# A change to a kernel

A Trainium2 kernel in raw Bass. Each change is traced through the code before it is run; then its result is given, and at the end why.

## The inputs

The reference program's inputs, by name, type and shape:

~~~text
x: float32 [64, 64, 128]
ctx_1024: float32 [64, 64, 128]
mask_BxS2_bk0: bool [64, 64]
L0_attn_params: float32 [16, 36]
L0_attn_Wv: float32 [128, 128]
L0_attn_bv: float32 [128]
L0_attn_Wo: float32 [128, 128]
L0_attn_bo: float32 [128]
L0_xattn_W_Q: float32 [128, 1024]
L0_xattn_W_K: float32 [128, 1024]
L0_xattn_W_V: float32 [128, 1024]
L0_xattn_W_O: float32 [1024, 128]
L0_ffn_Wqkv: float32 [6, 128, 3072]
L0_ffn_q_scale: float32 [6, 64]
L0_ffn_k_scale: float32 [6, 64]
L0_ffn_Wo: float32 [6, 1024, 128]
L0_ffn_ln_g: float32 [6, 128]
L0_ffn_ln_b: float32 [6, 128]
L0_ffn_W1: float32 [6, 128, 682]
L0_ffn_b1: float32 [6, 682]
L0_ffn_W2: float32 [6, 341, 128]
L0_ffn_b2: float32 [6, 128]
~~~

## The kernel

This version passes the check below. Parts that the changes do not touch are left out, as marked.

~~~python
import math
import numpy as np
from contextlib import ExitStack
import concourse.bass as bass
from concourse import mybir
FP32, BF16, I32, U8 = mybir.dt.float32, mybir.dt.bfloat16, mybir.dt.int32, mybir.dt.uint8
ALU = mybir.AluOpType
ACT = mybir.ActivationFunctionType
AX = mybir.AxisListType
BATCH, SEQ, DIM = 64, 64, 128
TILES = BATCH * SEQ // 128
HEADS, PAIRS = 16, 8
HD = 64
# ... lines 14 to 25 left out
def at_least(eng, sem, value):
    if not isinstance(value, int) or value > 0:
        eng.wait_ge(sem, value)
# ... lines 29 to 34 left out
def build(nc, x, ctx_in, mask, params, wvT, bv, woT_a, bo, wq, wk, wv, wo_x, wqkv, q_scale, k_scale, wo,
          ln_gT, ln_bT, w1, b1T, w2, b2, c_ident, c_shift, c_causal, c_rot, c_heads8, out):
    es = ExitStack()
    with es:
        def sb(name, shape, dt=FP32):
            return es.enter_context(nc.sbuf_tensor(name, shape, dt))
        def sem(name):
            return es.enter_context(nc.semaphore(name))
# ... lines 43 to 48 left out
        m.X = sb("X", [128, TILES, DIM])
        m.Y = sb("Y", [128, TILES, DIM])
# ... lines 51 to 105 left out
        m.mx = sb("mx", [128, 16])
# ... lines 107 to 122 left out
        m.psum = es.enter_context(nc.psum_tensor("bank", [128, 4096], FP32))
        m.bank = [m.psum[:, n * 512:(n + 1) * 512] for n in range(8)]
# ... lines 125 to 167 left out
def late_loads(m):
# ... lines 169 to 175 left out
    half = HD // 2
    wide = m.k_scale.rearrange("l (a d) -> a l d", a=1)
    loads.append((m.scales[:, 0, :, :], wide.to_broadcast([128, DEPTH, HD])))
    for to, frm in ((0, half), (half, 0)):
        loads.append((m.scales[:, 1, :, to:to + half], wide[:, :, frm:frm + half].to_broadcast([128, DEPTH, half])))
    return loads
def query_loads(m):
    half, loads = HD // 2, []
    for a in range(2):
        for z in range(2):
            rows = slice(64 * a + z, 64 * a + 64, 2)
            own, other = slice(z * half, z * half + half), slice((1 - z) * half, (1 - z) * half + half)
# ... lines 188 to 191 left out
def setup(nc, sem, m):
# ... lines 193 to 195 left out
    first = [(m.ident[:, :], m.c_ident), (m.heads8[:, :], m.c_heads8), (m.wvT_sb[:, :], m.wvT), (m.woT_sb[:, :], m.woT_a),
# ... lines 197 to 218 left out
    def _(dve):
        dve.wait_ge(early, 16 * len(first))
# ... lines 221 to 235 left out
    def _(act):
        for dst, src in first:
# ... lines 238 to 262 left out
def self_attention(nc, sem, m):
    N = TILES
# ... lines 265 to 274 left out
    s.side, s.side_copied, s.v, s.v_copied = sem("self_side"), sem("self_side_copied"), sem("self_v"), sem("self_v_copied")
    s.scores, s.mx, s.less, s.probs = sem("self_scores"), sem("self_mx"), sem("self_less"), sem("self_probs")
# ... lines 277 to 303 left out
    def _(pe):
# ... lines 305 to 307 left out
        def head_outputs(t):
            if exists(t):
                pe.wait_ge(s.p_copied, 2 * t + 2)
                pe.wait_ge(s.v_copied, t + 1)
# ... lines 312 to 319 left out
        def scores(t):
            if exists(t):
                pe.wait_ge(s.side_copied, t + 1)
                pe.wait_ge(s.masked, t + 1)
                at_least(pe, s.less, t)
                for bb in range(2):
                    for g in range(4):
# ... lines 327 to 329 left out
                        if bb == 1:
                            last.then_inc(s.scores, 1)
        def outputs_turned(t):
            if exists(t):
                pe.wait_ge(s.normal, t + 1)
                pe.wait_ge(s.v_copied, min(t + 3, N))
# ... lines 336 to 352 left out
        def values(t):
            if exists(t):
                at_least(pe, s.o_copied, t - 2)
                at_least(pe, s.v_copied, t)
                cols = m.wvT_sb[:, :].rearrange("p (c e d) -> p e c d", e=2, d=SD)
                for bb in range(2):
                    for e in range(2):
                        last = mm(V_BANK[64 * e:64 * e + 64, bb * 64:bb * 64 + 64], m.xsT[:, t % 2, bb * 64:bb * 64 + 64],
                                  cols[:, e, :, :], start=True, stop=True)
                last.then_inc(s.v, 1)
# ... lines 363 to 370 left out
        for i in range(N + 3):
            head_outputs(i - 3)
            scores(i - 1)
# ... lines 374 to 378 left out
            values(i)
            out_projection(i - 3)
    @m.scalar.append
    def _(act):
        def copy(dst, src):
            return nc.scalar.activation(dst, src, ACT.Copy)
        def values_out(t):
            if exists(t):
                act.wait_ge(s.v, t + 1)
                copy(m.self_V[:, t % 4, :, :, 0:SD].rearrange("p b c d -> p (b c) d"),
                     V_BANK[:, 0:128].rearrange("p (n d) -> p n d", d=SD)).then_inc(s.v_copied, 1)
        def exponents(t):
            if exists(t):
                act.wait_ge(s.less, t + 1)
                nc.scalar.activation(m.P[:, t % 2, :], m.P[:, t % 2, :], ACT.Exp, scale=SD ** -0.5).then_inc(s.probs, 1)
# ... lines 394 to 420 left out
        for i in range(N + 3):
            values_out(i - 1)
            exponents(i - 2)
# ... lines 424 to 431 left out
    def _(dve):
# ... lines 433 to 461 left out
        def less_maximum(t):
            if exists(t):
                mx = m.mx[:, :].rearrange("p (g j) -> p g j", j=4)
                dve.wait_ge(s.scores, 4 * t + 4)
                nc.vector.tensor_reduce(mx, s_all, AX.X, ALU.max).then_inc(s.mx, 1)
                dve.wait_ge(s.mx, t + 1)
                tt(m.P[:, t % 2, :].rearrange("p (g j k) -> p g j k", j=4, k=SEQ), s_all,
                   mx.unsqueeze(3).to_broadcast([128, 4, 4, SEQ]), ALU.subtract).then_inc(s.less, 1)
# ... lines 470 to 484 left out
        for i in range(N + 5):
# ... lines 486 to 489 left out
            less_maximum(i - 1)
# ... lines 491 to 525 left out
def cross_attention(nc, sem, m):
    N = TILES
# ... lines 528 to 537 left out
    s.q, s.q_copied, s.k, s.k_copied = pair("q"), pair("q_copied"), pair("k"), pair("k_copied")
    s.v, s.v_copied = pair("v"), pair("v_copied")
    s.scores, s.mx, s.less, s.probs = sem("cross_scores"), pair("mx"), pair("less"), pair("probs")
# ... lines 541 to 556 left out
    def _(pe):
# ... lines 558 to 575 left out
        def queries(t, j):
            if exists(t):
# ... lines 578 to 580 left out
                if j == 0:
                    at_least(pe, s.v_copied[1], t)
# ... lines 583 to 587 left out
        def keys(t, j):
            if exists(t):
                at_least(pe, s.less[j], t)
# ... lines 591 to 604 left out
        def scores(t):
            if exists(t):
                for j in range(2):
                    pe.wait_ge(s.q_copied[j], t + 1)
                    pe.wait_ge(s.k_copied[j], t + 1)
                at_least(pe, s.less[0], t)
                at_least(pe, s.less[1], t)
                crossed = ((0, 0), (1, 1), (0, 1), (1, 0))
                for a, bb in crossed:
                    half, seq = slice(64 * a, 64 * a + 64), 2 * t + bb
                    row = m.maskb[half, seq * SEQ:(seq + 1) * SEQ]
                    mm(S_BANK[a][64 * bb:64 * bb + 64, :], m.identb[half, half],
                       row.unsqueeze(1).to_broadcast([64, PAIRS, SEQ]), start=True, stop=False)
                for hp in range(PAIRS):
                    for a, bb in crossed:
# ... lines 620 to 622 left out
                        if hp == PAIRS - 1 and (a, bb) in ((0, 1), (1, 0)):
                            last.then_inc(s.scores, 1)
        def head_outputs(t):
            if exists(t):
                for j in range(2):
                    pe.wait_ge(s.v_copied[j], t + 1)
# ... lines 629 to 639 left out
        def values(t, bb):
            if exists(t):
                cols = WV.rearrange("p (j e n) -> p e j n", e=2, n=128)
                for e in range(2):
                    last = mm(V_BANK[bb][64 * e:64 * e + 64, :], m.ctxT[:, t % 2, bb * 64:bb * 64 + 64],
                              cols[:, e, :, :], start=True, stop=True)
                last.then_inc(s.v[bb], 1)
        for i in range(N + 2):
# ... lines 648 to 655 left out
            scores(i)
            head_outputs(i - 1)
            values(i, 1)
            values(i, 0)
    @m.scalar.append
    def _(act):
# ... lines 662 to 671 left out
        def keys_out(t, j):
            if exists(t):
                act.wait_ge(s.k[j], t + 1)
                copy(m.kT[:, t % 2, j * 512:(j + 1) * 512], KT_BANK[j][:, :]).then_inc(s.k_copied[j], 1)
        def values_out(t, bb):
            if exists(t):
                act.wait_ge(s.v[bb], t + 1)
                copy(m.V[:, t % 2, bb * 512:(bb + 1) * 512], V_BANK[bb][:, :]).then_inc(s.v_copied[bb], 1)
        def exponents(t, a):
            if exists(t):
                act.wait_ge(s.less[a], t + 1)
                part = m.P[:, t % 2, a * 512:(a + 1) * 512]
                nc.scalar.activation(part, part, ACT.Exp, scale=HD ** -0.5).then_inc(s.probs[a], 1)
# ... lines 685 to 697 left out
        m.cross_tail = lambda: normalised(N - 1)
        for i in range(N + 3):
            outputs_out(i - 2, 0)
            exponents(i - 1, 0)
            values_out(i - 1, 1)
            values_out(i - 1, 0)
            inputs_out(i)
            queries_out(i, 0)
            keys_out(i, 0)
# ... lines 707 to 709 left out
            keys_out(i, 1)
# ... lines 711 to 714 left out
            exponents(i, 1)
# ... lines 716 to 719 left out
    def _(dve):
# ... lines 721 to 723 left out
        def less_maximum(t, a):
            if exists(t):
                mx = m.mx[:, 8 * a:8 * a + 8]
                dve.wait_ge(s.scores, 2 * t + 2)
                nc.vector.tensor_reduce(mx, by_head(S_BANK[a][:, :]), AX.X, ALU.max).then_inc(s.mx[a], 1)
                dve.wait_ge(s.mx[a], t + 1)
                tt(by_head(m.P[:, t % 2, a * 512:(a + 1) * 512]), by_head(S_BANK[a][:, :]),
                   mx.unsqueeze(2).to_broadcast([128, 8, SEQ]), ALU.subtract).then_inc(s.less[a], 1)
# ... lines 732 to 749 left out
        for i in range(N + 2):
# ... lines 751 to 753 left out
            less_maximum(i, 1)
            less_maximum(i, 0)
# ... lines 756 to 791 left out
QUERIES, KEYS = 0, 1
STORED = 4
LAST = 8
class Counted:
    def __init__(self, sem, order):
        self.sem, self.order = sem, order
    def upto(self, part, tiles):
        return len(self.order) * (tiles - 1) + self.order.index(part) + 1 if tiles > 0 else 0
def local(nc, sem, m):
    N = TILES * DEPTH
    b = m.bank
    QK_BANK = {(QUERIES, 0): 6, (QUERIES, 1): 5, (KEYS, 0): 7, (KEYS, 1): 1}
    TURNED_IN, TURNED_OUT = b[6], b[5]
    KT_BANK, V_BANK, LENGTHS = (b[2], b[4]), (b[2], b[5]), b[0]
    S_BANK, PV_BANK = (b[0], b[7]), (b[4], b[6])
    OUT, FF_BANK, FF_OUT = b[4], (b[2], b[1], b[3]), b[3]
    def counted(name, *order):
        return Counted(sem("local_" + name), order)
    four = ((QUERIES, 0), (QUERIES, 1), (KEYS, 0), (KEYS, 1))
# ... lines 811 to 817 stand in the diff
    s.q_lengths_turned, s.q_floor = sem("local_q_lengths_turned"), sem("local_q_floor")
# ... lines 819 to 826 stand in the diff
    s.o, s.o_copied, s.wo, s.y1 = sem("local_o"), counted("o_copied", 1, 0), sem("local_wo"), sem("local_y1")
    s.stats, s.var, s.shift = sem("local_stats"), sem("local_var"), sem("local_shift")
    s.xn, s.xn_turned, s.xn_copied = sem("local_xn"), sem("local_xn_turned"), sem("local_xn_copied")
    s.ff, s.gelu, s.h, s.w2, s.y = sem("local_ff"), sem("local_gelu"), sem("local_h"), sem("local_w2"), sem("local_y")
    s.final, s.stored = sem("local_final"), sem("local_stored")
    def exists(t):
        return 0 <= t < N
    def tile_of(buf, t):
        return buf[:, t % TILES, :]
    def layer(t):
        return t // TILES
    out = m.out.rearrange("(t b) s d -> (b s) t d", b=2)
    @m.sync.append
    def _(sp):
# ... lines 841 to 845 left out
        def layer_input(t):
            if exists(t):
                at_least(sp, s.x_turned, t - 1)
                at_least(sp, s.y, t - TILES + 1)
                shifted(m.ystat, s.ystat[t % 2], t, t % 2)
        def ff_input(t):
            if exists(t):
                sp.wait_ge(s.y1, t + 1)
                at_least(sp, s.xn, t - 2)
                shifted(m.ys, s.ys[t % 2], t, t % 3)
        def probs_moved(t):
            if exists(t):
                sp.wait_ge(s.p_turned.sem, s.p_turned.upto(0, t + 1))
                z, done = m.Z[:, t % 2, :, :, :], s.p_moved[t % 2]
                for bb in range(2):
                    first, second = slice(64 * bb, 64 * bb + 32), slice(64 * bb + 32, 64 * bb + 64)
                    sp.dma_start(z[first, :, 0, :], z[first, :, 1, :]).then_inc(done, 16)
                    sp.dma_start(z[first, :, 2, :], z[second, :, 1, :]).then_inc(done, 16)
        def store(n):
            if n > 0 and n % STORED == 0:
                part = slice(n - STORED, n)
                sp.wait_ge(s.final, n)
                sp.dma_start(out[:, part, :], m.X[:, part, :]).then_inc(s.stored, 16)
        def weights(i):
            l, n = i // TILES, i % TILES
            first = l * TILES
            if n == 6 and l > 0:
                sp.wait_ge(s.ff, 3 * first)
# ... lines 874 to 880 stand in the diff
                    load_output_weights(sp, m, l + 1, (l + 1) % 2)
                if n == 9:
# ... lines 883 to 898 stand in the diff
        mm = nc.tensor.matmul
        def turned(dst, src):
            return nc.tensor.transpose(dst, src, m.ident[:, :])
        def input_turned(t):
            if exists(t):
                pe.wait_ge(s.ystat[t % 2], 48 * (t // 2) + 48)
                at_least(pe, s.o_copied.sem, s.o_copied.upto(0, t - 4))
                turned(TURNED_IN[:, 0:128], m.ystat[:, t % 2, :]).then_inc(s.x_turned, 1)
        def ff_out(t):
            if exists(t):
                pe.wait_ge(s.h, 3 * (t + 1))
                pe.wait_ge(m.w_2, 48 * layer(t) + 48)
                w2 = m.W2[:, layer(t) % 2, :]
                for c, (_, rows) in enumerate(FF_CHUNKS):
                    n = rows + (c == 2)
                    last = mm(FF_OUT[:, 0:128], m.H[0:n, t % 2, c, :], w2[0:n, c * 128:(c + 1) * 128],
                              start=(c == 0), stop=(c == 2))
                last.then_inc(s.w2, 1)
        def queries(t, j):
            if exists(t):
# ... lines 919 to 921 left out
                else:
                    at_least(pe, s.v_copied.sem, s.v_copied.upto(1, t))
                for n in range(4):
                    at = j * 512 + n * 128
                    last = mm(b[QK_BANK[QUERIES, j]][:, n * 128:(n + 1) * 128], m.WQ[:, layer(t) % 2, at:at + 128],
                              m.xsT[:, t % 2, :], start=True, stop=True)
                last.then_inc(s.qk.sem, 1)
        def query_lengths(t):
            if exists(t):
                pe.wait_ge(s.squared.sem, s.squared.upto((QUERIES, 1), t + 1))
                at_least(pe, s.less.sem, s.less.upto(0, t - 1))
                for v in range(2):
                    for g in range(4):
                        at = (4 * v + g) * 128
                        last = mm(LENGTHS[32 * g:32 * g + 32, 0:128], m.in_head[:, v, :], m.sq[:, QUERIES, at:at + 128],
                                  start=(v == 0), stop=(v == 1))
                last.then_inc(s.q_lengths, 1)
# ... lines 939 to 942 left out
        def keys(t, half):
            if exists(t):
                if half == 0:
                    pe.wait_ge(m.w_in, 64 * layer(t) + 64)
                    if t == 0:
                        pe.wait_ge(m.cross_y1, TILES)
                    at_least(pe, s.less.sem, s.less.upto(1, t - 1))
                else:
                    at_least(pe, s.h, 3 * (t - 7))
                if t < 2:
                    at_least(pe, s.rotated.sem, s.rotated.upto((KEYS, half), t))
                cols = m.WA[:, layer(t) % 2, INNER:2 * INNER].rearrange("p (h z d) -> p z h d", z=2, d=32)
                mm(b[QK_BANK[KEYS, half]][:, :], m.xsT[:, t % 2, :], cols[:, half, :, :], start=True, stop=True)\
                    .then_inc(s.qk.sem, 1)
        def keys_turned(t, j):
            if exists(t):
                pe.wait_ge(s.k_scaled.sem, s.k_scaled.upto(j, t + 1))
                if j == 1:
                    at_least(pe, s.y1, t - 3)
                for n in range(4):
                    at = j * 512 + n * 128
                    last = turned(KT_BANK[j][:, n * 128:(n + 1) * 128], m.RK[:, 0, at:at + 128])
# ... lines 965 to 977 stand in the diff
            if exists(t):
                pe.wait_ge(s.q_added[t % 2], 32 * (t // 2) + 32)
                pe.wait_ge(s.k_copied.sem, s.k_copied.upto(0, t + 1))
                pe.wait_ge(s.q_floor, min(t + 2, N))
                pe.wait_ge(s.rotated.sem, s.rotated.upto((KEYS, 0), min(t + 2, N)))
                if t == N - 1:
                    pe.wait_ge(s.less.sem, s.less.upto(1, t))
                crossed = ((0, 0), (1, 1), (0, 1), (1, 0))
                for a, bb in crossed:
                    half = slice(64 * a, 64 * a + 64)
                    mm(S_BANK[a][64 * bb:64 * bb + 64, :], m.identb[half, half], m.causalb[half, :],
                       start=True, stop=False)
                for hp in range(PAIRS):
                    for a, bb in crossed:
                        head, at = slice(64 * a, 64 * a + 64), hp * 128 + bb * 64
                        last = mm(S_BANK[a][64 * bb:64 * bb + 64, hp * 64:(hp + 1) * 64], m.RQ[head, t % 2, 0, at:at + 64],
                                  m.kT[head, t % 2, at:at + 64], start=False, stop=hp == PAIRS - 1)
                        if hp == PAIRS - 1 and (a, bb) in ((0, 1), (1, 0)):
                            last.then_inc(s.scores, 1)
        def ff_in(t):
            if exists(t):
                pe.wait_ge(s.xn_copied, t + 1)
                pe.wait_ge(m.w_1, 16 * layer(t) + 16)
                pe.wait_ge(s.v_copied.sem, s.v_copied.upto(0, min(t + 8, N)))
                at_least(pe, s.y, t)
                if t == 0:
                    pe.wait_ge(s.rotated.sem, s.rotated.upto((KEYS, 1), 8))
                for c, (at, rows) in enumerate(FF_CHUNKS):
                    for side, off in ((0, FF), (1, 0)):
                        last = mm(FF_BANK[c][0:rows, side * 128:(side + 1) * 128], m.W1[:, off + at:off + at + rows],
                                  m.xnT[:, t % 2, :], start=True, stop=True)
                    last.then_inc(s.ff, 1)
# ... lines 1010 to 1016 stand in the diff
                for hp in range(PAIRS):
                    for bb, a in ((0, 0), (1, 1), (0, 1), (1, 0)):
                        rows, head, vals = slice(64 * bb, 64 * bb + 64), slice(64 * a, 64 * a + 64), (2 * hp + a) * 64
                        probs = m.Z[rows, t % 2, a, 0:3:2, hp * 32:hp * 32 + 32]
                        last = mm(PV_BANK[bb][head, hp * 64:hp * 64 + 64], m.V[rows, t % 4, vals:vals + 64], probs,
                                  start=True, stop=True)
                        if hp == PAIRS - 1 and (bb, a) in ((0, 1), (1, 0)):
                            last.then_inc(s.o, 1)
        def out_projection(t):
            if exists(t):
                pe.wait_ge(s.o_copied.sem, s.o_copied.upto(0, t + 1))
                pe.wait_ge(m.w_out, 16 * layer(t) + 16)
                wo = m.WO[:, layer(t) % 2, :]
                for c in range(PAIRS):
                    last = mm(OUT[:, 0:128], m.OT[:, t % 2, c * 128:c * 128 + 128], wo[:, c * 128:(c + 1) * 128],
                              start=(c == 0), stop=(c == PAIRS - 1))
                last.then_inc(s.wo, 1)
        def normal_turned(t):
            if exists(t):
                pe.wait_ge(s.xn, t + 1)
                pe.wait_ge(s.rotated.sem, s.rotated.upto((QUERIES, 1), min(t + 7, N)))
                turned(TURNED_OUT[:, 0:128], m.xn[:, t % 2, :]).then_inc(s.xn_turned, 1)
        for i in range(N + LAST + 1):
            input_turned(i)
            out_projection(i - 5)
# ... lines 1042 to 1057 stand in the diff
    def _(act):
        def copy(dst, src):
            return nc.scalar.activation(dst, src, ACT.Copy)
        def input_out(t):
            if exists(t):
                act.wait_ge(s.x_turned, t + 1)
                copy(m.xsT[:, t % 2, :], TURNED_IN[:, 0:128]).then_inc(s.x_copied, 1)
        def outputs_out(t, e):
            if exists(t):
                act.wait_ge(s.o, 2 * t + 2)
                copy(m.OT[:, t % 2, :].rearrange("p (c b q) -> p b c q", b=2, q=SEQ)[:, e, :, :],
                     PV_BANK[e][:, :].rearrange("p (c q) -> p c q", q=SEQ)).then_inc(s.o_copied.sem, 1)
        def normal_out(t):
            if exists(t):
                act.wait_ge(s.xn_turned, t + 1)
                nc.scalar.activation(m.xnT[:, t % 2, :], TURNED_OUT[:, 0:128], ACT.Identity,
                                     scale=m.gcol[:, layer(t):layer(t) + 1], bias=m.bcol[:, layer(t):layer(t) + 1])\
                    .then_inc(s.xn_copied, 1)
        def squares(t, n, half):
            if exists(t):
                act.wait_ge(s.qk.sem, s.qk.upto((n, half), t + 1))
                bank = b[QK_BANK[n, half]]
                if n == QUERIES:
                    if half == 0:
                        at_least(act, s.q_lengths, t)
# ... lines 1083 to 1089 stand in the diff
                                         ACT.Square).then_inc(s.squared.sem, 1)
        def query_lengths_out(t):
            if exists(t):
                act.wait_ge(s.q_lengths, t + 1)
                copy(m.qlenT[:, :], LENGTHS[:, 0:128]).then_inc(s.q_lengths_copied, 1)
        def keys_out(t, j):
            if exists(t):
                act.wait_ge(s.k_turned.sem, s.k_turned.upto(j, t + 1))
                copy(m.kT[:, t % 2, j * 512:(j + 1) * 512], KT_BANK[j][:, :]).then_inc(s.k_copied.sem, 1)
        def exponents(t, a):
            if exists(t):
                act.wait_ge(s.scaled.sem, s.scaled.upto(a, t + 1))
                part = m.P[:, t % 2, a * 512:(a + 1) * 512]
                nc.scalar.activation(part, part, ACT.Exp, scale=8.0).then_inc(s.probs.sem, 1)
# ... lines 1104 to 1109 stand in the diff
                act.wait_ge(s.shift, t + 1)
                nc.scalar.activation(m.xn[:, t % 2, :], m.ys[:, t % 3, :], ACT.Identity, scale=m.rn[:, (t + 5) % 4, 32:33],
                                     bias=m.nmr[:, t % 2:t % 2 + 1]).then_inc(s.xn, 1)
        def seeded(i):
            if i < N + 5:
                act.wait_ge(s.q_floor, min(i + 1, N))
                act.wait_ge(s.k_floor, min(i + 1, N))
                at_least(act, s.variance, i - 4)
                nc.scalar.activation(m.seed[:, i % 2, :], m.ssm[:, i % 2, :].bitcast(I32), ACT.Exp, scale=SEED_SCALE,
                                     bias=m.seed_bias[:, 0:1]).then_inc(s.seed, 1)
        def gates(t):
            if exists(t):
                for c, (_, rows) in enumerate(FF_CHUNKS):
                    act.wait_ge(s.ff, 3 * t + c + 1)
                    nc.scalar.activation(m.G[0:rows, t % 2, c, :], FF_BANK[c][0:rows, 0:128], ACT.Gelu,
                                         bias=m.b1col[0:rows, 1, c, layer(t):layer(t) + 1]).then_inc(s.gelu, 1)
                if t + 6 < N:
                    nc.scalar.activation(m.spare[:, :], m.minus_half[:, :], ACT.Exp)
        for i in range(N + LAST + 1):
            input_out(i)
# ... lines 1130 to 1151 stand in the diff
    def _(dve):
        tt = nc.vector.tensor_tensor
        def attention_added(t):
            if exists(t):
                dve.wait_ge(s.wo, t + 1)
                y = tile_of(m.Y, t)
                tt(y, y, OUT[:, 0:128], ALU.add).then_inc(s.y1, 1)
        def ff_added(t):
            if exists(t):
                dve.wait_ge(s.w2, t + 1)
                y = tile_of(m.Y, t)
                tt(y, y, FF_OUT[:, 0:128], ALU.add).then_inc(s.y, 1)
                if layer(t) == DEPTH - 1:
                    x = tile_of(m.X, t)
                    dve.wait_ge(s.y, t + 1)
                    tt(x, x, y, ALU.add).then_inc(s.final, 1)
        def query_rotary(t, j):
            if exists(t):
                dve.wait_ge(s.squared.sem, s.squared.upto((QUERIES, j), t + 1))
                if j == 0:
                    at_least(dve, s.scores, 2 * (t - 1))
                both = m.RQ[:, t % 2, :, j * 512:(j + 1) * 512].rearrange("p s (n k) -> p s n k", k=SEQ)
                src = b[QK_BANK[QUERIES, j]][:, :].rearrange("p (n k) -> p n k", k=SEQ)
                tt(both, src.unsqueeze(1).to_broadcast([128, 2, 8, SEQ]),
                   m.q_tables[:, layer(t), :, :].unsqueeze(2).to_broadcast([128, 2, 8, SEQ]), ALU.mult)\
                    .then_inc(s.rotated.sem, 1)
# ... lines 1178 to 1184 stand in the diff
                src = b[QK_BANK[KEYS, half]][:, :].rearrange("p (h d) -> p h d", d=32)
                tab = m.tables[:, layer(t), half, :, :]
                tt(both, src.unsqueeze(1).to_broadcast([128, 2, 16, 32]), tab.unsqueeze(2).to_broadcast([128, 2, 16, 32]),
                   ALU.mult).then_inc(s.rotated.sem, 1)
        def query_floor(t):
            if exists(t):
                dve.wait_ge(s.q_lengths_turned, t + 1)
                at_least(dve, s.lengths, 8 * (t - 1))
                sums = LENGTHS[:, 128:256].rearrange("p (g r) -> p g r", r=32)[:, :, 0:4]
                nc.vector.tensor_scalar(m.ssm[:, t % 2, 0:16].rearrange("p (v g a) -> p v g a", v=2, a=2),
                                        sums.rearrange("p g (v a) -> p v g a", a=2), 1e-24, None, ALU.max)\
                    .then_inc(s.q_floor, 1)
        def statistics(t):
            if exists(t):
                dve.wait_ge(s.ys[t % 2], 48 * (t // 2) + 48)
                nc.vector.bn_stats(m.stats[:, :], m.ys[:, t % 3, :]).then_inc(s.stats, 1)
                dve.wait_ge(s.stats, t + 1)
                at_least(dve, s.shift, t - 1)
                nc.vector.bn_aggr(m.mv[:, t % 2, :], m.stats[:, :]).then_inc(s.var, 1)
                dve.wait_ge(s.var, t + 1)
                if t + 5 >= N:
                    dve.wait_ge(s.lengths, 8 * (t + 4))
                nc.vector.tensor_scalar(m.ssm[:, (t + 5) % 2, 32:33], m.mv[:, t % 2, 1:2], EPS, None, ALU.add)\
# ... lines 1208 to 1214 stand in the diff
            if exists(t):
                dve.wait_ge(s.summed, t + 1)
                nc.vector.tensor_scalar(m.ssm[:, t % 2, 16:32], m.ss[:, t % 2, :], 1e-24, None, ALU.max)\
                    .then_inc(s.k_floor, 1)
        def by_head(ap):
            return ap.rearrange("p (n k) -> p n k", k=SEQ)
        def maximum(t, a):
            if exists(t):
                dve.wait_ge(s.scores, 2 * t + 2)
                nc.vector.tensor_reduce(m.mx[:, 8 * a:8 * a + 8], by_head(S_BANK[a][:, :]), AX.X, ALU.max)\
                    .then_inc(s.mx.sem, 1)
        def less_maximum(t, a):
            if exists(t):
                dve.wait_ge(s.mx.sem, s.mx.upto(a, t + 1))
                at_least(dve, s.p_turned.sem, s.p_turned.upto(a, t - 1))
                tt(by_head(m.P[:, t % 2, a * 512:(a + 1) * 512]), by_head(S_BANK[a][:, :]),
                   m.mx[:, 8 * a:8 * a + 8].unsqueeze(2).to_broadcast([128, 8, SEQ]), ALU.subtract).then_inc(s.less.sem, 1)
        def probs_turned(t, a):
            if exists(t):
                dve.wait_ge(s.normal.sem, s.normal.upto(a, t + 1))
# ... lines 1235 to 1239 left out
        def row_sums(t, a):
            if exists(t):
                dve.wait_ge(s.probs.sem, s.probs.upto(a, t + 1))
                nc.vector.tensor_reduce(m.row_sum[:, 8 * a:8 * a + 8], by_head(m.P[:, t % 2, a * 512:(a + 1) * 512]),
                                        AX.X, ALU.add).then_inc(s.row_sum.sem, 1)
        def inverse_sums(t, a):
            if exists(t):
                dve.wait_ge(s.row_sum.sem, s.row_sum.upto(a, t + 1))
                nc.vector.reciprocal(m.inv_sum[:, t % 2, 8 * a:8 * a + 8], m.row_sum[:, 8 * a:8 * a + 8])\
                    .then_inc(s.inverse.sem, 1)
        def gated(t):
            if exists(t):
                for c, (_, rows) in enumerate(FF_CHUNKS):
                    dve.wait_ge(s.gelu, 3 * t + c + 1)
                    nc.vector.scalar_tensor_tensor(
                        out=m.H[0:rows, t % 2, c, :], in0=FF_BANK[c][0:rows, 128:256],
                        scalar=m.b1col[0:rows, 0, c, layer(t):layer(t) + 1],
                        in1=m.G[0:rows, t % 2, c, :], op0=ALU.add, op1=ALU.mult).then_inc(s.h, 1)
        for i in range(N + LAST + 1):
# ... lines 1259 to 1281 stand in the diff
        tt = nc.gpsimd.tensor_tensor
        def wide(small):
            return small.unsqueeze(2).to_broadcast([128, 8, HD])
        def by_head(ap):
            return ap.rearrange("p (n k) -> p n k", k=HD)
        def queries_added(t):
            if exists(t):
                pool.wait_ge(s.rotated.sem, s.rotated.upto((QUERIES, 1), t + 1))
                for z in range(2):
                    pool.dma_start(m.RQ[z:128:2, t % 2, 0, :], m.RQ[1 - z:128:2, t % 2, 1, :], accum_op=ALU.add)\
# ... lines 1292 to 1298 stand in the diff
                if j == 1:
                    pool.wait_ge(s.k_added, 16 * t + 16)
                    pool.wait_ge(s.lengths, 8 * t + 8)
                part = by_head(m.RK[:, 0, j * 512:(j + 1) * 512])
                tt(part, part, wide(m.rn[:, t % 4, 16 + 8 * j:24 + 8 * j]), ALU.mult).then_inc(s.k_scaled.sem, 1)
        def scores_scaled(t, a):
            if exists(t):
                pool.wait_ge(s.less.sem, s.less.upto(a, t + 1))
                part = by_head(m.P[:, t % 2, a * 512:(a + 1) * 512])
                tt(part, part, wide(m.rn[:, t % 4, a:16:2]), ALU.mult).then_inc(s.scaled.sem, 1)
        def probs_scaled(t, a):
            if exists(t):
                pool.wait_ge(s.inverse.sem, s.inverse.upto(a, t + 1))
# ... lines 1312 to 1327 left out
                    pool.wait_ge(s.lengths, done + 3)
                    tt(m.rn[:, i % 4, :], y, m.rn_a[:, :], ALU.mult).then_inc(s.lengths, 1)
                    y = m.rn[:, i % 4, :]
        def mean_shift(t):
            if exists(t):
                pool.wait_ge(s.lengths, 8 * (t + 6))
                at_least(pool, s.xn, t - 1)
                nc.gpsimd.tensor_scalar(m.nmr[:, t % 2:t % 2 + 1], m.mv[:, t % 2, 0:1], m.rn[:, (t + 5) % 4, 32:33], -1.0,
                                        ALU.mult, ALU.mult).then_inc(s.shift, 1)
        for i in range(N + LAST + 1):
            probs_scaled(i - 3, 1)
            probs_scaled(i - 3, 0)
# ... lines 1340 to 1349 stand in the diff
    c = {}
    c["c_ident"] = np.eye(128, dtype=f32)
    t = np.arange(128)
    c["c_shift"] = ((t[None, :] == t[:, None] + 1) & (t[None, :] % SEQ != 0)).astype(f32)
    q, k = t[:, None] % SEQ, np.arange(512)[None, :] % SEQ
    c["c_causal"] = np.where((k > q) | (q > k + WINDOW), f32(MASKED), f32(0))
    half = np.arange(0, HD, 2, dtype=f32)
    inv_freq = (1.0 / np.power(f32(10000.0), half / f32(HD))).astype(f32)
    pos = np.arange(SEQ, dtype=f32)
    freqs = np.tile(pos[:, None] * inv_freq[None, :], (1, 2)).astype(f32)
    base = ((half + f32(0.4 * HD)) / f32(1.4 * HD)).astype(f32)
    power = ((pos - SEQ // 2) / (WINDOW // 2)).astype(f32)
# ... lines 1362 to 1390 left out
~~~

## The check

Each version is built for the chip and then run in the instruction-level simulator with its race detector on. The run must end, and the outputs must be finite and agree with the reference within bounds. A version can fail by a data race, a semaphore race, a deadlock, NaN or inf, wrong values, a read of memory that it has not written, or a refusal by the build. The simulator fills memory that was never written with NaN and refuses most reads of bytes that still belong to an earlier tile. The race detector takes semaphore waits and drains, with what follows from them, as order. Queue order serves between TensorE's matmuls and transposes, except in the row-tile case below; on another engine it does not order a compute instruction's write after an earlier compute instruction's read, whatever the distance. It also counts as data races, when nothing orders them, two engines on one PSUM bank and 32-partition quadrant, reads included; two matmuls from different row tiles of one tiling mode into one bank and quadrant; and two Pool instructions in which different Q7 cores both read or both write the same 16 partitions, the cores being counted from each operand's start partition. A wait on an engine's compute instruction covers its earlier compute instructions. Most reads of SBUF or PSUM bytes last written under another tensor's name are refused, padding included.

## Change 1, to the kernel above

~~~diff
--- before.py
+++ after.py
@@ -811,7 +811,7 @@
     s = Names()
     s.ystat, s.ys = ([sem(f"local_{name}_even"), sem(f"local_{name}_odd")] for name in ("ystat", "ys"))
     s.x_turned, s.x_copied = sem("local_x_turned"), sem("local_x_copied")
-    s.qk, s.squared, s.rotated = counted("qk", *four), counted("squared", (QUERIES, 0), (QUERIES, 1), (KEYS, 1), (KEYS, 0)), counted("rotated", (QUERIES, 0), (QUERIES, 1), (KEYS, 1), (KEYS, 0))
+    s.qk, s.squared, s.rotated = counted("qk", *four), counted("squared", *four), counted("rotated", *four)
     s.summed, s.k_floor = sem("local_summed"), sem("local_k_floor")
     s.variance, s.seed, s.lengths = sem("local_variance"), sem("local_seed"), sem("local_lengths")
     s.q_lengths, s.q_lengths_copied = sem("local_q_lengths"), sem("local_q_lengths_copied")
@@ -819,8 +819,8 @@
     s.q_added, s.k_added = [sem("local_q_added_even"), sem("local_q_added_odd")], sem("local_k_added")
     s.k_scaled = counted("k_scaled", 1, 0)
     s.k_turned, s.k_copied = counted("k_turned", 1, 0), counted("k_copied", 1, 0)
-    s.v, s.v_copied = counted("v", 1, 0), counted("v_copied", 1, 0)
-    s.scores, s.mx, s.less = sem("local_scores"), counted("mx", 1, 0), counted("less", 0, 1)
+    s.v, s.v_copied = counted("v", 0, 1), counted("v_copied", 0, 1)
+    s.scores, s.mx, s.less = sem("local_scores"), counted("mx", 1, 0), counted("less", 1, 0)
     s.scaled, s.probs, s.row_sum = counted("scaled", 0, 1), counted("probs", 1, 0), counted("row_sum", 1, 0)
     s.inverse, s.normal = counted("inverse", 1, 0), counted("normal", 1, 0)
     s.p_turned, s.p_moved = counted("p_turned", 1, 0), [sem("local_p_moved_even"), sem("local_p_moved_odd")]
@@ -874,7 +874,7 @@
                 load_first_ff(sp, m, l)
             if l + 1 < DEPTH:
                 if 2 <= n < 6:
-                    at_least(sp, s.v.sem, s.v.upto(0, first))
+                    at_least(sp, s.v.sem, s.v.upto(1, first))
                     load_input_weights(sp, m, l + 1, (l + 1) % 2, n - 2)
                 if n == 8:
                     at_least(sp, s.wo, first)
@@ -883,16 +883,16 @@
                     at_least(sp, s.w2, first)
                     load_second_ff(sp, m, l + 1, (l + 1) % 2)
                 if n == TILES - 1:
-                    sp.wait_ge(s.v.sem, s.v.upto(0, first + TILES))
+                    sp.wait_ge(s.v.sem, s.v.upto(1, first + TILES))
                     load_value_weights(sp, m, l + 1)
         layer_input(0)
-        for i in range(N + LAST + 1):
-            ff_input(i - 5)
+        for i in range(N + LAST + 2):
+            ff_input(i - 6)
+            probs_moved(i - 4)
             layer_input(i + 1)
-            store(i - LAST - (N - TILES))
+            store(i - LAST - 1 - (N - TILES))
             if i < N:
                 weights(i)
-            probs_moved(i - 3)
         sp.wait_ge(s.stored, 16 * (TILES // STORED))
     @m.tensor.append
     def _(pe):
@@ -965,13 +965,13 @@
                 last.then_inc(s.k_turned.sem, 1)
         def values(t, j):
             if exists(t):
-                if j == 1:
+                if j == 0:
                     pe.wait_ge(m.w_v, 16 * layer(t) + 16)
+                    at_least(pe, s.k_copied.sem, s.k_copied.upto(0, t))
+                else:
                     at_least(pe, s.xn_copied, t - 5)
                     if t < 7:
                         pe.wait_ge(s.rotated.sem, s.rotated.upto((QUERIES, 1), t + 1))
-                else:
-                    at_least(pe, s.k_copied.sem, s.k_copied.upto(0, t))
                 mm(V_BANK[j][:, :], m.xsT[:, t % 2, :], m.WV[:, j * 512:(j + 1) * 512], start=True, stop=True)\
                     .then_inc(s.v.sem, 1)
         def scores(t):
@@ -1010,7 +1010,7 @@
         def head_outputs(t):
             if exists(t):
                 pe.wait_ge(s.p_moved[t % 2], 64 * (t // 2) + 64)
-                pe.wait_ge(s.v_copied.sem, s.v_copied.upto(0, t + 1))
+                pe.wait_ge(s.v_copied.sem, s.v_copied.upto(1, t + 1))
                 pe.wait_ge(s.k_copied.sem, s.k_copied.upto(1, min(t + 4, N)))
                 if t < 2:
                     pe.wait_ge(s.rotated.sem, s.rotated.upto((QUERIES, 0), t + 5))
@@ -1042,16 +1042,16 @@
             queries(i, 0)
             queries(i, 1)
             keys(i, 0)
+            keys_turned(i - 1, 1)
+            ff_out(i - 8)
+            query_lengths(i)
+            keys_turned(i - 1, 0)
             keys(i, 1)
-            keys_turned(i - 1, 1)
-            query_lengths(i)
-            ff_out(i - 8)
-            keys_turned(i - 1, 0)
+            normal_turned(i - 6)
+            values(i, 0)
             query_lengths_turned(i)
-            normal_turned(i - 6)
+            values(i, 1)
             head_outputs(i - 4)
-            values(i, 1)
-            values(i, 0)
             scores(i - 1)
             ff_in(i - 7)
     @m.scalar.append
@@ -1083,7 +1083,7 @@
                     nc.scalar.activation(m.sq[:, n, half * 512:(half + 1) * 512], bank[:, :], ACT.Square)\
                         .then_inc(s.squared.sem, 1)
                 else:
-                    if half == 1:
+                    if half == 0:
                         at_least(act, s.summed, t)
                     by_half = m.sq[:, n, :].rearrange("p (h z d) -> p z h d", z=2, d=32)
                     nc.scalar.activation(by_half[:, half, :, :], bank[:, :].rearrange("p (h d) -> p h d", d=32),
@@ -1104,6 +1104,8 @@
         def values_out(t, bb):
             if exists(t):
                 act.wait_ge(s.v.sem, s.v.upto(bb, t + 1))
+                if bb == 0:
+                    at_least(act, s.o, 2 * (t - 3))
                 copy(m.V[:, t % 4, bb * 512:(bb + 1) * 512], V_BANK[bb][:, :]).then_inc(s.v_copied.sem, 1)
         def normalised(t):
             if exists(t):
@@ -1130,22 +1132,22 @@
             gates(i - 8)
             squares(i, QUERIES, 0)
             squares(i, QUERIES, 1)
+            squares(i, KEYS, 0)
+            if i == 0:
+                m.cross_tail()
             normalised(i - 6)
             keys_out(i - 1, 1)
+            keys_out(i - 1, 0)
+            query_lengths_out(i)
+            normal_out(i - 6)
             squares(i, KEYS, 1)
-            if i == 0:
-                m.cross_tail()
-            query_lengths_out(i)
-            squares(i, KEYS, 0)
-            normal_out(i - 6)
-            keys_out(i - 1, 0)
             exponents(i - 2, 1)
-            values_out(i, 1)
+            exponents(i - 2, 0)
+            values_out(i, 0)
             outputs_out(i - 4, 1)
-            values_out(i, 0)
             outputs_out(i - 4, 0)
             seeded(i)
-            exponents(i - 2, 0)
+            values_out(i, 1)
             if i % TILES == 20 and i + TILES < N:
                 m.order_queries(act, i // TILES + 1)
     @m.vector.append
@@ -1178,7 +1180,7 @@
         def key_rotary(t, half):
             if exists(t):
                 dve.wait_ge(s.squared.sem, s.squared.upto((KEYS, half), t + 1))
-                if half == 1:
+                if half == 0:
                     at_least(dve, s.k_turned.sem, s.k_turned.upto(0, t))
                 dst = m.RK[:, 0, half:half + 1]
                 both = bass.AP(dst.tensor, dst.offset, [dst.ap[0], [1025 if half == 0 else 1023, 2], [64, 16], [2, 32]])
@@ -1208,7 +1210,7 @@
                     .then_inc(s.variance, 1)
         def squares_summed(t):
             if exists(t):
-                dve.wait_ge(s.squared.sem, s.squared.upto((KEYS, 0), t + 1))
+                dve.wait_ge(s.squared.sem, s.squared.upto((KEYS, 1), t + 1))
                 nc.vector.tensor_reduce(m.ss[:, t % 2, :], m.sq[:, KEYS, :].rearrange("p (h d) -> p h d", d=HD), AX.X,
                                         ALU.add).then_inc(s.summed, 1)
         def key_floor(t):
@@ -1259,23 +1261,23 @@
             query_rotary(i, 0)
             query_rotary(i, 1)
             ff_added(i - 8)
+            key_rotary(i, 0)
             key_rotary(i, 1)
             query_floor(i)
-            key_rotary(i, 0)
             squares_summed(i)
+            key_floor(i)
             statistics(i - 5)
-            key_floor(i)
             probs_turned(i - 3, 1)
             probs_turned(i - 3, 0)
+            row_sums(i - 2, 1)
             maximum(i - 1, 1)
             maximum(i - 1, 0)
-            less_maximum(i - 1, 0)
-            row_sums(i - 2, 1)
+            row_sums(i - 2, 0)
+            attention_added(i - 4)
             less_maximum(i - 1, 1)
             inverse_sums(i - 2, 1)
-            attention_added(i - 4)
             gated(i - 7)
-            row_sums(i - 2, 0)
+            less_maximum(i - 1, 0)
             inverse_sums(i - 2, 0)
     @m.gpsimd.append
     def _(pool):
@@ -1292,7 +1294,7 @@
                         .then_inc(s.q_added[t % 2], 16)
         def keys_added(t):
             if exists(t):
-                pool.wait_ge(s.rotated.sem, s.rotated.upto((KEYS, 0), t + 1))
+                pool.wait_ge(s.rotated.sem, s.rotated.upto((KEYS, 1), t + 1))
                 pool.dma_start(m.RK[:, 0, :], m.RK[:, 1, :], accum_op=ALU.add).then_inc(s.k_added, 16)
         def keys_scaled(t, j):
             if exists(t):
@@ -1340,10 +1342,10 @@
             keys_added(i)
             queries_added(i)
             inverse_lengths(i)
+            keys_scaled(i, 1)
             mean_shift(i - 5)
-            keys_scaled(i, 1)
+            keys_scaled(i, 0)
             scores_scaled(i - 1, 0)
-            keys_scaled(i, 0)
             scores_scaled(i - 1, 1)
 def constants():
     f32 = np.float32
~~~

### Trace

1. The hunks in diff order.
   - Counters: `squared` and `rotated` go to order Q0, Q1, K0, K1. `v` and `v_copied` go to (0, 1), and `less` goes to (1, 0).
   - SP: weight waits use `s.v.upto(1, ...)`. `ff_input` runs at i-6, `probs_moved` at i-4, the store is one trip later, and there is one more trip.
   - PE `values`: the waits swap between j = 0 (bank 2) and j = 1 (bank 5).
   - PE `head_outputs`: `v_copied.upto(1, t + 1)`.
   - PE loop: a new order of keys, turns, values and `ff_out`.
   - ACT `squares`: the `summed` wait moves to half 0.
   - ACT `values_out`: a new wait on `s.o` for slot t % 4 of `m.V`.
   - ACT loop: a new order.
   - DVE `key_rotary` and `squares_summed`: the guards follow the new half order.
   - DVE loop: `less_maximum(i - 1, 1)` now comes before `less_maximum(i - 1, 0)`.
   - Pool: `keys_added` waits for K1, and `keys_scaled` and `mean_shift` are reordered.

2. Do the issue orders match the new counters?
   - ACT squares and DVE rotary both issue Q0, Q1, K0, K1.
   - PE issues `values(i, 0)` then `values(i, 1)`, and ACT copies in that order.
   - DVE issues less 1, then 0.
   - Pool `scores_scaled` still runs 0, 1, as `scaled` says. Its wait for a = 0 is 2t + 2, which covers both parts. All of these match.

3. SP: the last trip is i = N + 9, so the store argument reaches N + 9 - 9 - (N - 32) = 32, the last part. `ff_input(i - 6)` at trip i + 1 feeds `statistics(i - 5)` of DVE trip i. SP reaches it after `probs_moved(i - 4)` (DVE trip i - 1), `layer_input(i + 1)` and `weights(i)`. At n = 31 the last of these waits for `values(i, 1)`, whose printed waits need nothing from `statistics(i - 5)`. At n = 6 it waits for `ff_in(i - 7)`, which needs `query_floor(i)`, placed before `statistics(i - 5)`. No cycle appears.

4. DVE `attention_added(i - 4)` needs `out_projection(i - 4)`, which is in PE trip i + 1. Can PE finish trip i without DVE's later items? `scores(i - 1)` needs `query_floor(i)` and `key_rotary(i, 0)`, both earlier in the DVE trip. `ff_in(i - 7)` needs `s.y` from `ff_added(i - 8)`, also earlier. ACT's `outputs_out(i - 4, 0)` follows exponents that depend on DVE trip i - 1. It closes.

5. Bank 2 holds `KT_BANK[0]`, `V_BANK[0]` and `FF_BANK[0]`. `values(i, 0)` waits `k_copied.upto(0, t)`, which covers the copy of `keys_turned(i - 1, 0)`. `ff_in` waits `v_copied.upto(0, t + 8)`. The next turn follows `ff_out(i - 8)`, whose wait on `s.h` covers the gating reads. In the first trips, `queries(t, 1)` waits `v_copied.upto(1, t)`, now the later part, so it covers both. Closed.

6. Bank 1 holds K1 and `FF_BANK[1]`. `rotated.upto((KEYS, 0), ...)` in `scores` no longer covers K1. Does `ff_in(i - 7)` overwrite bank 1 under `key_rotary(i, 1)`? `scores(i - 1)` comes before it on PE and waits `s.q_floor` ≥ i + 1. DVE issues `key_rotary(i, 1)` before `query_floor(i)`, so that wait covers the read. The ACT square is covered through `s.squared`. Closed.

7. Bank 5: `normal_turned(i - 6)` waits rotated Q1 of tile i. `values(i, 1)` waits `xn_copied` ≥ i - 5, the copy of tile i - 6. Slot t % 4 of `m.V`: `at_least(act, s.o, 2 * (t - 3))` covers tile t - 4. PE's `head_outputs(i - 4)` does not need `values_out(i, ...)`, so there is no cycle.

8. Banks 0 and 7 are `S_BANK[0]` and `S_BANK[1]`, read by `less_maximum`. For a middle t:
   - `keys(t + 1, 0)` waits `less.upto(1, t)` = 2(t - 1) + 1, which is part 1 of tile t - 1, so bank 7 is free.
   - `query_lengths(t + 1)` waits `less.upto(0, t)` = 2(t - 1) + 2, which is part 0, so bank 0 is free.
   - Both precede `scores(t)` on PE. Closed for every t up to N - 2.

9. Last tile, t = N - 1, at PE trip N. `keys(N, 0)` and `query_lengths(N)` do not exist. The special line stands in for them: `if t == N - 1: pe.wait_ge(s.less.sem, s.less.upto(1, t))`. Under the old order (0, 1) its value was 2(N - 1), meaning both parts through tile N - 2. Under (1, 0) it is 2(N - 2) + 1, so `less_maximum(N - 2, 0)` is not included. That instruction reads `S_BANK[0]`, bank 0, and `scores(N - 1)` writes bank 0 with `start=True`. Does another wait cover the read?

10. The read is issued at DVE trip N - 1, after `gated(N - 8)`, with only `inverse_sums` behind it. PE's waits up to `scores(N - 1)` reach these DVE points:
   - `ff_out(N - 8)` waits `s.h` = 3(N - 7), which is `gated(N - 8)`, one step before the read.
   - `q_floor` N and rotated K0 N are earlier in DVE trip N - 1.
   - `keys_turned(N - 1, 1)` waits y1 ≥ N - 4, which is `attention_added(N - 5)`, earlier.
   - `head_outputs(N - 4)` waits `p_moved`, from `probs_turned(N - 4)`, earlier.

11. Indirect paths. `k_copied.upto(0, N)` leads to ACT `keys_out(N - 1, 0)` and so to Pool `keys_scaled(N - 1, 0)`. Pool issues that before `scores_scaled(N - 2, 0)`, the consumer of less part 0. ACT's earlier items in trip N are `gates(N - 8)`, `normalised(N - 6)` (shift from Pool trip N - 1, before `scores_scaled(N - 2, 0)`) and `keys_out`. `exponents(N - 2, 0)` comes after them, so nothing carries `less_maximum(N - 2, 0)` to PE. Of the left-out lines, the PE ones after `query_lengths` and in the queries take no part in trip N as far as the printed calls show.

12. The accesses are thus a PE write and a DVE read of bank 0 in all four quadrants, with no order. The Trainium skill's PSUM page says engines must be semaphore-guarded by bank and quadrant, and that the hardware does not arbitrate. `m.mx` is affected too: `maximum(N - 1, 0)` writes `mx[:, 0:8]`, which `less_maximum(N - 2, 0)` reads. The only link was `s.scores` through the PE wait, and that is now lost. DVE queue order does not count for a write after a read.

13. Weighing: no cycle, wrong slot or unwritten read was found, and the middle trips are covered. The short wait at t = N - 1 leaves bank 0 unordered on every schedule. The `mx` race follows from the same loss. The forecast is a data race, met near the end of the run.

Verdict before the run: it fails with a data race (chance of passing: 6 in 100).

### Result

The version failed with a data race.

~~~text
PsumBankConflict: PSUM bank conflict (core 0): PE WRITE(bank) and the earlier DVE READ(bank) both use PSUM bank 0, partitions 0-31, and nothing orders them: the earlier instruction is DVE instruction #5414 and engine PE is only synchronized with DVE instructions through #5413.
Prior Instruction I-60914 : DVE TensorTensor wait:S[local_p_turned]>=378 out=[dt.float32@P_set:[[2048, 128], [1, 512]]] in=[dt.float32@bank_set:[[4096, 128], [1, 512]], dt.float32@mx_set:[[16, 128], [1, 8], [0, 64]]] op=AluOpType.subtract  update:S[local_less]++1
Current Instruction I-38019 :  PE Matmult wait:S[local_less]>=381 out=[dt.float32@bank_set:[[4096, 64], [1, 512]]] in=[dt.bfloat16@causalb_set:[[512, 64], [1, 512]], dt.bfloat16@identb_set:[[128, 64], [1, 64]]] start_tensor_calc=True stop_tensor_calc=False tile_size=(64, 64) tile_position=(0, 0) 
~~~

## Trying a fix

Step 9 found it. PE waits `local_less` ≥ 381 = 2 · 190 + 1, so N is 192; DVE #5414 is `less_maximum(190, 0)`, reading bank 0, while that wait reaches only #5413. The reorder to (1, 0) shortened it; part 0 must be named, giving 382.

~~~diff
--- before.py
+++ after.py
@@ -982,5 +982,5 @@
                 pe.wait_ge(s.rotated.sem, s.rotated.upto((KEYS, 0), min(t + 2, N)))
                 if t == N - 1:
-                    pe.wait_ge(s.less.sem, s.less.upto(1, t))
+                    pe.wait_ge(s.less.sem, s.less.upto(0, t))
                 crossed = ((0, 0), (1, 1), (0, 1), (1, 0))
                 for a, bb in crossed:
~~~

The wait becomes 382, the last subtraction of tile 190, so banks 0 and 7 are free and `maximum(191, 0)` is ordered after the old `m.mx` read through `s.scores`. That subtraction is in DVE trip 191 and needs nothing from PE's `scores(191)`, so no cycle arises. In the tail, `ff_out` covers bank 5 through `gates` and bank 4 through `gated`. A fault in a left-out line or in the last trips remains the risk. Chance of passing: 88 in 100.

The patched version passed the check.

The pass confirms that the longer wait suffices in the simulator; the patched version was not run on a chip. The patch cures the fault and gives up only the overlap of `scores(191)` with the last subtraction, which the starting kernel did not have either. In the try, "that wait reaches only #5413" is false: `local_less` ≥ 381 reaches `less_maximum(190, 1)`, and #5413 is the later `gated(184)`, reached through `s.h` in `ff_out(184)`.

## Why change 1 failed

The deciding rule is that of the Trainium skill's PSUM page: two engines on one bank and quadrant must be kept apart by semaphores. Before the change, part 1 came second, so the tail wait covered both parts of the tile before the last. On the chip, an overlap would raise `PSUM_COLLISION` and corrupt data, and a mask matmul before the read would spoil the scores. How often the timing overlaps was not run.

The trace in hindsight. The forecast was right. Step 9 decided it, by recounting the tail wait, and steps 10 and 11 closed the other paths.

Step 12 is false in "`m.mx` is affected too" and "The only link was `s.scores`"; step 13 repeats it in "The `mx` race follows from the same loss". Before `maximum(N - 1, 0)`, DVE issues `row_sums(N - 2, 1)`. That waits for `exponents(N - 2, 1)`, which waits `scaled.upto(1, N - 1)` = 2·190 + 2 = 382. This includes `scores_scaled(N - 2, 0)`, which waited for `less` 382, so the `mx` read is ordered in the failing version as well as in the patched version.

Step 5's use of the `else` in `queries` and step 11's dismissal of unseen PE lines rested on left-out lines. The message settles that no path reached PE.

Step 1 is false in "the waits swap" for `values`: only the wait on `m.w_v` moved, from j = 1 to j = 0, while `k_copied` stays with j = 0 and `xn_copied` with j = 1. Steps 5 and 7 use the right waits, so nothing rests on it.

To carry over. When a change reorders the parts of a counted semaphore, recompute every `upto` on it, especially a special wait for the last tile that stands in for guards whose later trips do not exist.
